# Layer-1 window loop: attention-input transpose moved one window ahead and the query projection moved to the first piece

A Trainium2 kernel in raw Bass, reviewed for correctness before it was run.

## The reference

~~~python
import numpy as np
import jax
import jax.numpy as jnp
def _softmax(x, axis=-1):
    return jax.nn.softmax(x, axis=axis)
def _gelu(x):
    return jax.nn.gelu(x, approximate=True)
def _silu(x):
    return jax.nn.silu(x)
def _sigmoid(x):
    return jax.nn.sigmoid(x)
def _layernorm(x, axis=-1, eps=1e-05):
    m = jnp.mean(x, axis=axis, keepdims=True)
    v = jnp.var(x, axis=axis, keepdims=True)
    return (x - m) / jnp.sqrt(v + eps)
def _scatter_add(tgt, idx, src, axis=0):
    return tgt.at[idx].add(src)
def _segment_sum(src, seg, n):
    return jax.ops.segment_sum(src, seg, n)
kernel_name = 'mk_gps_d1_gnn_r8_fda3bc'
def setup_inputs(seed: int=0):
    np.random.seed(seed)
    _w = jnp.asarray
    def _rec_inputs():
        import jax
        import jax.numpy as jnp
        _gk = jax.random.key(seed)
        x = -0.000124 + 1 * jax.random.normal(jax.random.fold_in(_gk, 1), (6250, 256), jnp.float32)
        src = jax.random.randint(jax.random.fold_in(_gk, 2), (200000,), 0, 6250, jnp.int32)
        dst = jax.random.randint(jax.random.fold_in(_gk, 3), (200000,), 0, 6250, jnp.int32)
        _o = jnp.argsort(dst, stable=True)
        src = src[_o]
        dst = dst[_o]
        edge_weight = jax.random.uniform(jax.random.fold_in(_gk, 12), (200000,), jnp.float32, 0.0, 0.999999)
        return (x, src, dst, edge_weight)
    x, src, dst, edge_weight = _rec_inputs()
    def _L0_gnn_setup():
        import jax, jax.numpy as jnp
        import numpy as np
        N_NODES = 18870
        N_EDGES = 150000
        DIM = 256
        EPS = 1e-05
        def _layer_norm(x, g, b):
            mu = jnp.mean(x, axis=-1, keepdims=True)
            var = jnp.mean(jnp.square(x - mu), axis=-1, keepdims=True)
            return (x - mu) * jax.lax.rsqrt(var + EPS) * g + b
        def _gcn_conv(x, edge_index, edge_weight, W, b):
            n = x.shape[0]
            row, col = (edge_index[0], edge_index[1])
            loop = jnp.arange(n, dtype=row.dtype)
            row = jnp.concatenate([row, loop])
            col = jnp.concatenate([col, loop])
            ew = jnp.concatenate([edge_weight, jnp.ones((n,), dtype=x.dtype)])
            deg = jax.ops.segment_sum(ew, col, num_segments=n)
            dis = jnp.where(deg > 0, jax.lax.rsqrt(jnp.where(deg > 0, deg, 1.0)), 0.0)
            norm = dis[row] * ew * dis[col]
            h = x @ W.T
            msg = h[row] * norm[:, None]
            out = jax.ops.segment_sum(msg, col, num_segments=n)
            return out + b
        def _block(x, edge_index, edge_weight, g, bln, W, b):
            h = _layer_norm(x, g, bln)
            h = _gcn_conv(h, edge_index, edge_weight, W, b)
            h = jax.nn.relu(h)
            return x + h
        key = jax.random.key(seed)
        ks = jax.random.split(key, 8)
        s = 0.05
        return {'x': jax.random.normal(ks[0], (N_NODES, DIM), dtype=jnp.float32), 'edge_index': jax.random.randint(ks[1], (2, N_EDGES), 0, N_NODES, dtype=jnp.int64) if jax.config.jax_enable_x64 else jax.random.randint(ks[1], (2, N_EDGES), 0, N_NODES).astype(jnp.int32), 'edge_weight': jax.random.uniform(ks[2], (N_EDGES,), dtype=jnp.float32), 'ln6_g': jnp.ones((DIM,), jnp.float32), 'ln6_b': jnp.zeros((DIM,), jnp.float32), 'W6': jax.random.normal(ks[3], (DIM, DIM), jnp.float32) * s, 'b6': jnp.zeros((DIM,), jnp.float32), 'ln7_g': jnp.ones((DIM,), jnp.float32), 'ln7_b': jnp.zeros((DIM,), jnp.float32), 'W7': jax.random.normal(ks[4], (DIM, DIM), jnp.float32) * s, 'b7': jnp.zeros((DIM,), jnp.float32), 'Wp': jax.random.normal(ks[5], (DIM, DIM), jnp.float32) * s, 'bp': jnp.zeros((DIM,), jnp.float32)}
    _L0_gnn_all = _L0_gnn_setup()
    _L0_gnn_in = {k: v for k, v in _L0_gnn_all.items() if k in ('ln6_g', 'ln6_b', 'W6', 'b6', 'ln7_g', 'ln7_b', 'W7', 'b7', 'Wp', 'bp')}
    del _L0_gnn_all
    def _L0_mix_setup():
        import jax, jax.numpy as jnp
        import numpy as np
        NHEAD = 8
        ATT_EPS = 1e-06
        LN_EPS = 1e-05
        def _layernorm(x, g, b):
            mu = jnp.mean(x, axis=-1, keepdims=True)
            var = jnp.mean(jnp.square(x - mu), axis=-1, keepdims=True)
            return (x - mu) * jax.lax.rsqrt(var + LN_EPS) * g + b
        key = jax.random.key(seed)
        ks = jax.random.split(key, 7)
        N, L, C = (4, 2048, 256)
        s = 1.0 / np.sqrt(C)
        return {'x': jax.random.normal(ks[0], (N, L, C), jnp.float32), 'Wq': jax.random.normal(ks[1], (C, C), jnp.float32) * s, 'Wk': jax.random.normal(ks[2], (C, C), jnp.float32) * s, 'Wv': jax.random.normal(ks[3], (C, C), jnp.float32) * s, 'Wm': jax.random.normal(ks[4], (C, C), jnp.float32) * s, 'W1': jax.random.normal(ks[5], (2 * C, 2 * C), jnp.float32) * (1.0 / np.sqrt(2 * C)), 'W2': jax.random.normal(ks[6], (2 * C, C), jnp.float32) * (1.0 / np.sqrt(2 * C)), 'g1': jnp.ones((C,), jnp.float32), 'b1': jnp.zeros((C,), jnp.float32), 'g2': jnp.ones((C,), jnp.float32), 'b2': jnp.zeros((C,), jnp.float32)}
    _L0_mix_all = _L0_mix_setup()
    _L0_mix_in = {k: v for k, v in _L0_mix_all.items() if k in ('Wq', 'Wk', 'Wv', 'Wm', 'W1', 'W2', 'g1', 'b1', 'g2', 'b2')}
    del _L0_mix_all
    def _L0_ffn_setup():
        import jax, jax.numpy as jnp
        import numpy as np
        B, S, D, E, H, K = (4, 512, 256, 8, 512, 2)
        key = jax.random.key(seed)
        ks = jax.random.split(key, 6)
        x = jax.random.normal(ks[0], (B, S, D), jnp.float32)
        Wg = jax.random.normal(ks[1], (D, E), jnp.float32) * 0.02
        bg = jnp.zeros((E,), jnp.float32)
        W1 = jax.random.normal(ks[2], (E, D, H), jnp.float32) * 0.02
        b1 = jnp.zeros((E, H), jnp.float32)
        W2 = jax.random.normal(ks[3], (E, H, D), jnp.float32) * 0.02
        b2 = jnp.zeros((E, D), jnp.float32)
        return {'x': x, 'Wg': Wg, 'bg': bg, 'W1': W1, 'b1': b1, 'W2': W2, 'b2': b2}
    _L0_ffn_all = _L0_ffn_setup()
    _L0_ffn_in = {k: v for k, v in _L0_ffn_all.items() if k in ('Wg', 'bg', 'W1', 'b1', 'W2', 'b2')}
    del _L0_ffn_all
    return {'x': x, 'src': src, 'dst': dst, 'edge_weight': edge_weight, 'L0_gnn_ln6_g': _L0_gnn_in['ln6_g'], 'L0_gnn_ln6_b': _L0_gnn_in['ln6_b'], 'L0_gnn_W6': _L0_gnn_in['W6'], 'L0_gnn_b6': _L0_gnn_in['b6'], 'L0_gnn_ln7_g': _L0_gnn_in['ln7_g'], 'L0_gnn_ln7_b': _L0_gnn_in['ln7_b'], 'L0_gnn_W7': _L0_gnn_in['W7'], 'L0_gnn_b7': _L0_gnn_in['b7'], 'L0_gnn_Wp': _L0_gnn_in['Wp'], 'L0_gnn_bp': _L0_gnn_in['bp'], 'L0_mix_Wq': _L0_mix_in['Wq'], 'L0_mix_Wk': _L0_mix_in['Wk'], 'L0_mix_Wv': _L0_mix_in['Wv'], 'L0_mix_Wm': _L0_mix_in['Wm'], 'L0_mix_W1': _L0_mix_in['W1'], 'L0_mix_W2': _L0_mix_in['W2'], 'L0_mix_g1': _L0_mix_in['g1'], 'L0_mix_b1': _L0_mix_in['b1'], 'L0_mix_g2': _L0_mix_in['g2'], 'L0_mix_b2': _L0_mix_in['b2'], 'L0_ffn_Wg': _L0_ffn_in['Wg'], 'L0_ffn_bg': _L0_ffn_in['bg'], 'L0_ffn_W1': _L0_ffn_in['W1'], 'L0_ffn_b1': _L0_ffn_in['b1'], 'L0_ffn_W2': _L0_ffn_in['W2'], 'L0_ffn_b2': _L0_ffn_in['b2']}
def reference(x, src, dst, edge_weight, L0_gnn_ln6_g, L0_gnn_ln6_b, L0_gnn_W6, L0_gnn_b6, L0_gnn_ln7_g, L0_gnn_ln7_b, L0_gnn_W7, L0_gnn_b7, L0_gnn_Wp, L0_gnn_bp, L0_mix_Wq, L0_mix_Wk, L0_mix_Wv, L0_mix_Wm, L0_mix_W1, L0_mix_W2, L0_mix_g1, L0_mix_b1, L0_mix_g2, L0_mix_b2, L0_ffn_Wg, L0_ffn_bg, L0_ffn_W1, L0_ffn_b1, L0_ffn_W2, L0_ffn_b2):
    import jax
    import jax.numpy as jnp
    def _L0_gnn_ref(x, edge_index, edge_weight, ln6_g, ln6_b, W6, b6, ln7_g, ln7_b, W7, b7, Wp, bp):
        import jax, jax.numpy as jnp
        import numpy as np
        N_NODES = 18870
        N_EDGES = 150000
        DIM = 256
        EPS = 1e-05
        def _layer_norm(x, g, b):
            mu = jnp.mean(x, axis=-1, keepdims=True)
            var = jnp.mean(jnp.square(x - mu), axis=-1, keepdims=True)
            return (x - mu) * jax.lax.rsqrt(var + EPS) * g + b
        def _gcn_conv(x, edge_index, edge_weight, W, b):
            n = x.shape[0]
            row, col = (edge_index[0], edge_index[1])
            loop = jnp.arange(n, dtype=row.dtype)
            row = jnp.concatenate([row, loop])
            col = jnp.concatenate([col, loop])
            ew = jnp.concatenate([edge_weight, jnp.ones((n,), dtype=x.dtype)])
            deg = jax.ops.segment_sum(ew, col, num_segments=n)
            dis = jnp.where(deg > 0, jax.lax.rsqrt(jnp.where(deg > 0, deg, 1.0)), 0.0)
            norm = dis[row] * ew * dis[col]
            h = x @ W.T
            msg = h[row] * norm[:, None]
            out = jax.ops.segment_sum(msg, col, num_segments=n)
            return out + b
        def _block(x, edge_index, edge_weight, g, bln, W, b):
            h = _layer_norm(x, g, bln)
            h = _gcn_conv(h, edge_index, edge_weight, W, b)
            h = jax.nn.relu(h)
            return x + h
        x = _block(x, edge_index, edge_weight, ln6_g, ln6_b, W6, b6)
        x = _block(x, edge_index, edge_weight, ln7_g, ln7_b, W7, b7)
        return x @ Wp.T + bp
    def _L0_mix_ref(x, Wq, Wk, Wv, Wm, W1, W2, g1, b1, g2, b2):
        import jax, jax.numpy as jnp
        import numpy as np
        NHEAD = 8
        ATT_EPS = 1e-06
        LN_EPS = 1e-05
        def _layernorm(x, g, b):
            mu = jnp.mean(x, axis=-1, keepdims=True)
            var = jnp.mean(jnp.square(x - mu), axis=-1, keepdims=True)
            return (x - mu) * jax.lax.rsqrt(var + LN_EPS) * g + b
        N, L, C = x.shape
        H = NHEAD
        D = C // H
        q = (x @ Wq).reshape(N, L, H, D)
        k = (x @ Wk).reshape(N, L, H, D)
        v = (x @ Wv).reshape(N, L, H, D)
        Q = jax.nn.elu(q) + 1.0
        K = jax.nn.elu(k) + 1.0
        v = v / L
        KV = jnp.einsum('nshd,nshv->nhdv', K, v)
        Z = 1.0 / (jnp.einsum('nlhd,nhd->nlh', Q, K.sum(axis=1)) + ATT_EPS)
        msg = jnp.einsum('nlhd,nhdv,nlh->nlhv', Q, KV, Z) * L
        msg = msg.reshape(N, L, C) @ Wm
        msg = _layernorm(msg, g1, b1)
        h = jnp.concatenate([x, msg], axis=-1) @ W1
        h = jax.nn.relu(h) @ W2
        msg = _layernorm(h, g2, b2)
        return x + msg
    def _L0_ffn_ref(x, Wg, bg, W1, b1, W2, b2):
        import jax, jax.numpy as jnp
        import numpy as np
        B, S, D, E, H, K = (4, 512, 256, 8, 512, 2)
        Bv, Sv, Dv = x.shape
        gate_scores = x @ Wg + bg
        _, idx = jax.lax.top_k(gate_scores, K)
        mask = jax.nn.one_hot(idx, E, dtype=x.dtype).sum(axis=-2)
        xf = x.reshape(-1, Dv)
        mf = mask.reshape(-1, E)
        h = jax.nn.gelu(jnp.einsum('td,edh->teh', xf, W1) + b1[None], approximate=False)
        y = jnp.einsum('teh,ehd->ted', h, W2) + b2[None]
        out = jnp.einsum('ted,te->td', y, mf)
        return out.reshape(Bv, Sv, Dv)
    edge_index = jnp.stack([src, dst])
    xn = _layernorm(x, axis=-1)
    x = x + _L0_gnn_ref(xn, edge_index, edge_weight, L0_gnn_ln6_g, L0_gnn_ln6_b, L0_gnn_W6, L0_gnn_b6, L0_gnn_ln7_g, L0_gnn_ln7_b, L0_gnn_W7, L0_gnn_b7, L0_gnn_Wp, L0_gnn_bp) + _L0_mix_ref(xn[None], L0_mix_Wq, L0_mix_Wk, L0_mix_Wv, L0_mix_Wm, L0_mix_W1, L0_mix_W2, L0_mix_g1, L0_mix_b1, L0_mix_g2, L0_mix_b2)[0]
    x = x + _L0_ffn_ref(_layernorm(x, axis=-1)[None], L0_ffn_Wg, L0_ffn_bg, L0_ffn_W1, L0_ffn_b1, L0_ffn_W2, L0_ffn_b2)[0]
    return x
_drawn_inputs = setup_inputs
def setup_inputs(seed=0):
    import zlib
    import numpy as np
    out = dict(_drawn_inputs(seed))
    spreads = {'L0_gnn_ln6_g': (1.0, 0.6),
     'L0_gnn_ln6_b': (0.0, 0.32),
     'L0_gnn_b6': (0.0, 0.314),
     'L0_gnn_ln7_g': (1.0, 0.6),
     'L0_gnn_ln7_b': (0.0, 0.38),
     'L0_gnn_b7': (0.0, 0.321),
     'L0_gnn_bp': (0.0, 0.1),
     'L0_mix_g1': (1.0, 0.2),
     'L0_mix_b1': (0.0, 0.1),
     'L0_mix_g2': (1.0, 0.2),
     'L0_mix_b2': (0.0, 0.1),
     'L0_ffn_bg': (0.0, 0.1),
     'L0_ffn_b1': (0.0, 0.548),
     'L0_ffn_b2': (0.0, 0.1)}
    factors = {}
    for name, (base, spread) in spreads.items():
        noise = np.random.default_rng([zlib.crc32(name.encode()), seed]).standard_normal(out[name].shape)
        drawn = base * np.exp(spread * noise) if base else spread * noise
        out[name] = jnp.asarray(drawn.astype(out[name].dtype))
    for name, factor in factors.items():
        out[name] = (out[name] * factor).astype(out[name].dtype)
    return out
~~~

## The kernel before

This version passed the check below.

Parts that the change does not touch are left out, as marked.

~~~python
from contextlib import ExitStack
import numpy as np
import concourse.bass as bass
from concourse import mybir
ALU = mybir.AluOpType
ACT = mybir.ActivationFunctionType
AX = mybir.AxisListType
F32 = mybir.dt.float32
I32 = mybir.dt.int32
BF16 = mybir.dt.bfloat16
F16 = mybir.dt.float16
P = 128
N_NODES, N_EDGES, D = 6250, 200000, 256
KB = D // P
W = -(-N_NODES // P)
NCH = -(-N_EDGES // P)
U = 4
PIECES = 8
STATIC = U * PIECES
SLOTS = 16
EARLY = 2, 1
RU = 2
NCOL = -(-(NCH + STATIC + 2 * U) // 8) * 8
RB = -(-NCH // P)
REST_FROM = NCOL
HEADS, HD = 8, 32
HPB = P // HD
NE, HID = 8, 512
HBLK = HID // P
EW_COLS = NE * (KB * HID + HBLK * D)
EW_STEP = -(-EW_COLS // W // 8) * 8
Z_UP, W_UP, H_UP = 1024.0, 1024.0, 256.0
HALVES = ((0, 0), (0, 1), (1, 0))
EPS = 1e-5
ATT_EPS = 1e-6
Q, QN = 4, P // 4
PARTS = 3
XG = 7
H_ACT = 4 * XG
RSQRT_BITS = 0x5F3759DF
NEWTON = 3
LN_LINKS = 5 + 3 * NEWTON
WEIGHT_LOADS = 20
N_CONSTS = 16
# ... lines 45 to 52 left out
def gps_kernel(nc, x, src_cols, dst_cols, ew_cols, dst_rows, vecs, W6T, W7T, WpT, Wq, Wk, Wv, Wm, W1, W2,
               ln_cols, mix_cols, Wg, bg, eW, eb1, eb2, out):
    with ExitStack() as ctx:
        def sb(name, shape, dt=F32):
            return ctx.enter_context(nc.sbuf_tensor(name, shape, dt))
        sems = {}
        class Sems:
            def __getitem__(self, name):
                if name not in sems:
                    sems[name] = ctx.enter_context(nc.semaphore(name))
# ... lines 63 to 65 left out
        xn_d = nc.dram_tensor("xn_d", [(W + 1) * P, D], F32).ap()
        h1_d = nc.dram_tensor("h1_d", [(W + 2) * P, D], F32).ap()
        h2_d = nc.dram_tensor("h2_d", [(W + 2) * P, D], F32).ap()
        x1_d = nc.dram_tensor("x1_d", [(W + 1) * P, D], F32).ap()
        r_d = nc.dram_tensor("r_d", [(W + 1) * P, D], F32).ap()
# ... lines 71 to 118 left out
        xn_keep = sb("xn_keep", [P, D])
        u1 = sb("u1", [P, D]); u2 = sb("u2", [P, D]); u3 = sb("u3", [P, D]); u4 = sb("u4", [P, D]); u5 = sb("u5", [P, D])
        u6 = sb("u6", [P, D]); u7 = sb("u7", [P, D]); u8 = sb("u8", [P, D])
        vx = sb("vx", [P, KB, P + 1])
# ... lines 123 to 129 left out
        bank = [ctx.enter_context(nc.psum_tensor(f"bank{i}", [P, 512], F32)) for i in range(8)]
# ... lines 131 to 183 left out
        def _(sp):
# ... lines 185 to 193 left out
                n += 1
            for i in range(5):
                sp.dma_start(vec[:, i, :], vecs[i:i + 1, :].to_broadcast([P, D])).then_inc(s["weights_in"], 16)
                n += 1
            with nc.allow_non_contiguous_dma(reason="a few columns"):
                sp.dma_start(lncol[:, :, :], ln_cols).then_inc(s["weights_in"], 16)
                sp.dma_start(mixcol[:, :, :], mix_cols).then_inc(s["weights_in"], 16)
                sp.dma_start(wg[:, :, :], Wg.rearrange("(k p) n -> p k n", p=P)).then_inc(s["weights_in"], 16)
                sp.dma_start(bgr[:, :], bg.to_broadcast([P, NE])).then_inc(s["weights_in"], 16)
                sp.dma_start(eb1c[:, :, :], eb1).then_inc(s["weights_in"], 16)
                sp.dma_start(eb2r[:, :], eb2).then_inc(s["weights_in"], 16)
                n += 6
            assert n == WEIGHT_LOADS
            sp.wait_ge(s["consts"], N_CONSTS)
            for table, b in ((xn_d, W), (h1_d, 0), (h1_d, W + 1), (h2_d, W + 1), (x1_d, W), (r_d, 0)):
                sp.dma_start(rows(table, b), zero_tile[:, :]).then_inc(s["blank_out"], 16)
            def tile(t, b):
                r0 = sp.snap(t * P) if not isinstance(t, int) else t * P
                sp.wait_ge(s["xn_done"], t + 1)
                sp.dma_start(xn_d[bass.ds(r0, P), :], t_b[b][:, :]).then_inc(s[f"xn_out{b}"], 16)
            tile(0, 0)
            with sp.Fori(0, (W - 1) // 2) as p:
                tile(2 * p + 1, 1)
                tile(2 * p + 2, 0)
            sp.wait_ge(s["dis_set"], 1)
            for q in range(Q):
                sp.dma_start(dis[q * QN:(q + 1) * QN, 1:W + 1], dis_q[:, q, :]).then_inc(s["dis_in"], 16)
            for n in range(W // XG):
                mine = n % 2 == 0
                g = n // 2 if mine else H_ACT // XG + n // 2
                sp.wait_ge(s["h_dve" if mine else "h_act"], (n // 2 + 1) * XG)
                sp.dma_start(h1_d[(g * XG + 1) * P:((g + 1) * XG + 1) * P, :].rearrange("(t p) d -> p t d", p=P),
                             xh[:, g * XG:(g + 1) * XG, :]).then_inc(s["h1_out"], 16)
            sp.wait_ge(s["blank_out"], 16 * 6)
            sp.wait_ge(s["kv_acc"], W)
            sp.wait_ge(s["h1_out"], 16 * (W // XG))
            for b in range(2):
                sp.wait_ge(s[f"xn_out{b}"], 16 * ((W + 1 - b) // 2))
            sp.sem_inc(s["table1"], 1)
            sp.dma_start(hself[:, :], rows(h1_d, 1)).then_inc(s["self_in"], 16)
            sp.dma_start(u1[:, :], rows(xn_d, 0)).then_inc(s["xn_in"], 16)
            with sp.Fori(0, W) as w:
                here, after, after2 = sp.snap(w * P), sp.snap((w + 1) * P), sp.snap((w + 2) * P)
                piece = sp.snap(w * EW_STEP)
                sp.wait_ge(s["ew_low"], w)
                sp.dma_start(ew_in[:, :], eW[:, bass.ds(piece, EW_STEP)]).then_inc(s["experts_in"], 16)
                sp.wait_ge(s["self_used"], w + 1)
                sp.dma_start(hself[:, :], h1_d[bass.ds(after2, P), :]).then_inc(s["self_in"], 16)
                sp.wait_ge(s["r_done"], w)
                sp.dma_start(u2[:, :], x[bass.ds(here, P), :]).then_inc(s["x_again"], 16)
                sp.wait_ge(s["xn1_tp"], w + 1)
                sp.wait_ge(s["xn_kept"], w + 1)
                sp.dma_start(u1[:, :], xn_d[bass.ds(after, P), :]).then_inc(s["xn_in"], 16)
                sp.wait_ge(s["h2_done"], w + 1)
                sp.dma_start(h2_d[bass.ds(here, P), :], u4[:, :]).then_inc(s["h2_out"], 16)
                sp.wait_ge(s["x1_done"], w + 1)
                sp.dma_start(x1_d[bass.ds(here, P), :], u5[:, :]).then_inc(s["x1_out"], 16)
                sp.wait_ge(s["r_done"], w + 1)
                sp.dma_start(r_d[bass.ds(after, P), :], u6[:, :]).then_inc(s["r_out"], 16)
            sp.wait_ge(s["h2_done"], W + 1)
            sp.dma_start(rows(h2_d, W), u4[:, :]).then_inc(s["h2_out"], 16)
            sp.wait_ge(s["h2_out"], 16 * (W + 1))
            sp.wait_ge(s["x1_out"], 16 * W)
            sp.wait_ge(s["r_out"], 16 * W)
            sp.wait_ge(s["self_in"], 16 * (W + 1))
            sp.wait_ge(s["xn_in"], 16 * (W + 1))
            sp.sem_inc(s["table2"], 1)
            sp.dma_start(hself[:, :], rows(h2_d, 1)).then_inc(s["self2_in"], 16)
            sp.dma_start(u1[:, :], rows(x1_d, 0)).then_inc(s["x1_in"], 16)
            def out_tile(w):
                sp.wait_ge(s["facc"], (NE + 1) * (w + 1))
                sp.dma_start(rows(out, w), u8[:, :]).then_inc(s["out_stored"], 16)
            def r_tile(w):
                sp.wait_ge(s["x3_done"], w)
                sp.dma_start(u2[:, :], rows(r_d, w)).then_inc(s["r_in"], 16)
            with sp.Fori(0, W) as w:
                here, nxt, nxt2 = sp.snap(w * P), sp.snap((w + 1) * P), sp.snap((w + 2) * P)
                sp.wait_ge(s["x3_done"], w)
                sp.dma_start(u2[:, :], r_d[bass.ds(here, P), :]).then_inc(s["r_in"], 16)
                sp.wait_ge(s["acc2_read"], w + 1)
                sp.dma_start(hself[:, :], h2_d[bass.ds(nxt2, P), :]).then_inc(s["self2_in"], 16)
                sp.wait_ge(s["x2_done"], w + 2)
                sp.dma_start(u1[:, :], x1_d[bass.ds(nxt, P), :]).then_inc(s["x1_in"], 16)
                sp.wait_ge(s["facc"], (NE + 1) * (w + 1))
                sp.dma_start(out[bass.ds(here, P), :], u8[:, :]).then_inc(s["out_stored"], 16)
            r_tile(W)
            out_tile(W)
            out_tile(W + 1)
            sp.wait_ge(s["out_stored"], 16 * (W + 2))
            sp.wait_ge(s["self2_in"], 16 * (W + 1))
            sp.wait_ge(s["x1_in"], 16 * (W + 1))
        @block.gpsimd
        def _(pool):
            c = s["consts"]
            n = 0
            def const(ins):
                nonlocal n
                n += 1
                ins.then_inc(c, 1)
            const(pool.memset(ident[:, :], 0.0))
            const(pool.memset(ones_row[:, :], 1.0))
            const(pool.memset(zero_tile[:, :], 0.0))
            const(pool.memset(headmask[:, :], 1.0))
            const(pool.memset(valid[:, :], 1.0))
            const(pool.memset(lowtri[:, :, :], 1.0))
            const(pool.iota(iota_p[:, :], [[1, P]], channel_multiplier=0, allow_small_or_imprecise_dtypes=True))
            const(pool.iota(iota_q[:, :], [[1, Q * W]], channel_multiplier=0, allow_small_or_imprecise_dtypes=True))
            const(pool.memset(win_first[:, W:W + 1], 0.0))
            const(pool.iota(win_first[:, 0:W], [[P, W]], channel_multiplier=0, allow_small_or_imprecise_dtypes=True))
            const(pool.iota(chunk_id[:, :], [[P, RB]], channel_multiplier=1, allow_small_or_imprecise_dtypes=True))
            pool.wait_ge(c, n)
            const(pool.affine_select(out=ident[:, :], in_=ident[:, :], compare_op=ALU.not_equal, fill=1.0, base=0,
                                     pattern=[[-1, P]], channel_multiplier=1))
            const(pool.affine_select(out=valid[:, :], in_=valid[:, :], compare_op=ALU.is_ge, fill=0.0,
                                     base=N_NODES - 1, pattern=[[-P, W]], channel_multiplier=-1))
            const(pool.affine_select(out=headmask[:, :], in_=headmask[:, :], compare_op=ALU.is_ge, fill=0.0,
                                     base=0, pattern=[[-HD, HPB]], channel_multiplier=1))
            const(pool.affine_select(out=lowtri[:, :, :], in_=lowtri[:, :, :], compare_op=ALU.is_ge, fill=0.0,
                                     base=-1, pattern=[[1, NE], [-1, NE]], channel_multiplier=0))
            pool.wait_ge(c, n)
            const(pool.affine_select(out=headmask[:, :], in_=headmask[:, :], compare_op=ALU.is_ge, fill=0.0,
                                     base=HD - 1, pattern=[[HD, HPB]], channel_multiplier=-1))
            assert n == N_CONSTS
            pool.wait_ge(s["range_parts"], 2)
            pool.partition_all_reduce(range_all, range_part, P, bass.bass_isa.ReduceOp.max).then_inc(s["range_max"], 1)
            def gathers(layer, table):
                pool.wait_ge(s[f"table{layer + 1}"], 1)
                def groups(w, some):
                    for n in range(some.start * U, some.stop * U):
                        slot = n % SLOTS
                        if n % U == 0:
                            pool.wait_ge(s["idx_set"], layer * W * STATIC + w * STATIC + n + U)
                            pool.sem_inc(s["pool_gate"], 1)
# ... lines 327 to 350 left out
        def _(act):
# ... lines 352 to 394 left out
            with act.Fori(0, W) as w:
                act.wait_ge(s["xn1_tp"], w + 1)
                act.wait_ge(s["hh_ps"], w)
                act.copy(xT[:, :, :], half(5)).then_inc(s["xn1T_set"], 1)
                act.wait_ge(s["q_min"], w + 1)
                act.activation(t_a[1][:, :], t_a[0][:, :], ACT.Exp).then_inc(s["q_exp"], 1)
                act.wait_ge(s["x1_done"], w)
                act.copy(xn_keep[:, :], u1[:, :]).then_inc(s["xn_kept"], 1)
                act.wait_ge(s["experts_in"], 16 * (w + 1))
                act.activation(ew_part[0][:, bass.ds(w * EW_STEP, EW_STEP)], ew_in[:, :], ACT.Copy,
# ... lines 405 to 410 left out
                act.wait_ge(s["mn_tp"], w + 1)
                act.copy(nT[:, :, :], half(5)).then_inc(s["mnT_set"], 1)
                act.wait_ge(s["hh_ps"], w + 1)
                act.wait_ge(s["y1_ps"], w)
# ... lines 415 to 473 left out
        def _(dve):
# ... lines 475 to 613 left out
            def keys(t):
# ... lines 615 to 619 left out
                dve.wait_ge(s["kv_acc"], t)
                dve.scalar_tensor_tensor(out=u1[:, :], in0=wide(3), scalar=0.0, in1=u3[:, :], op0=ALU.max,
                                         op1=ALU.add).then_inc(s["k_done"], 1)
            degrees_rest(*degrees(0, 0, first_column(dve, 0))[0])
# ... lines 624 to 638 left out
            ch.link(dve.tensor_scalar(deg, deg_q[:, :], 1.0, None, ALU.add))
            ch.link(dve.tensor_scalar(pos, deg, 0.0, None, ALU.is_gt))
            ch.link(dve.tensor_scalar(deg, deg, float(np.finfo(np.float32).tiny), None, ALU.max))
            inv_sqrt(dve, ch, deg, t1, y, t2)
            dve.memset(dis[:, 0:1], 0.0)
            dve.tensor_tensor(dis_q[:, :, :].rearrange("p q w -> p w q"), y.rearrange("p (w q) -> p w q", q=Q),
                              pos.rearrange("p (w q) -> p w q", q=Q), ALU.mult).then_inc(s["dis_set"], 1)
            dve.wait_ge(s["dis_in"], 16 * Q)
            dve.wait_ge(s["h_set"], W)
            with dve.Fori(0, H_ACT) as t:
                row = xh[:, bass.ds(t, 1), :].rearrange("p a b -> p (a b)")
                dve.tensor_scalar(row, row, dis[:, bass.ds(t + 1, 1)], None, ALU.mult).then_inc(s["h_dve"], 1)
            dve.wait_ge(s["kv_acc"], W)
            for k in range(KB):
                dve.tensor_tensor(kvx[:, k, 0:P].rearrange("p (h d) -> p h d", h=HPB),
                                  bank[5 + k][:, 0:P].rearrange("p (h d) -> p h d", h=HPB),
                                  headmask[:, :].unsqueeze(2).to_broadcast([P, HPB, HD]), ALU.mult)
                last = dve.tensor_scalar(kvx[:, k, P:P + HPB], headmask[:, :], bank[5 + k][:, P:P + 1], None, ALU.mult)
            last.then_inc(s["kvx_set"], 1)
            dve.memset(u3[:, :], 0.0).then_inc(s["z1_done"], 1)
            def scatter_group(v, k, first):
                dve.wait_ge(s["main_used"], v + k * U + U)
                slot = k * U % SLOTS
                dve.tensor_copy(idx_s[:, slot:slot + U], src_row[:, bass.ds(first + k * U, U)]).then_inc(s["idx_set"], U)
                for j in range(U):
                    c = first + (k * U + j)
                    m = dve.tensor_scalar(ss[:, slot + j, :], iw[:, :], dst_f[:, bass.ds(c, 1)],
                                          ew[:, bass.ds(c, 1)], ALU.is_equal, ALU.mult)
                m.then_inc(s["main_set"], U)
            def scatter_rest(lo, end, off):
                with dve.Fori(lo + STATIC, end, RU) as col0:
                    dve.wait_ge(s["rest_used"], col0 + off + RU)
                    dve.tensor_copy(idx_r[:, :], src_row[:, bass.ds(col0, RU)]).then_inc(s["idx_rest_set"], RU)
                    for j in range(RU):
                        m = dve.tensor_scalar(sr[:, j, :], iw_rest[:, :], dst_f[:, bass.ds(col0 + j, 1)],
                                              ew[:, bass.ds(col0 + j, 1)], ALU.is_equal, ALU.mult)
                    m.then_inc(s["rest_set"], RU)
            def set_window(layer, w, node_w):
                dve.tensor_scalar(iw[:, :], iota_p[:, :], win_first[:, bass.ds(node_w, 1)], None,
                                  ALU.add).then_inc(s["iw_set"], 1)
                dve.wait_ge(s["iw_set"], layer * W + w + 1)
            def set_rest(layer, w):
                dve.tensor_scalar(iw_rest[:, :], iota_p[:, :], win_first[:, bass.ds(w, 1)], None,
                                  ALU.add).then_inc(s["iw_rest_set"], 1)
                dve.wait_ge(s["iw_rest_set"], layer * W + w + 1)
            dve.wait_ge(s["tab_set"], 7)
            set_window(0, 0, 0)
            first = first_column(dve, 0)
            for k in range(5):
                scatter_group(0, k, first)
            def window1(w, last=False):
                tc = Chain(dve, s["dve_l1"], 2 * LN_LINKS + 6, w)
                lo = first_column(dve, w)
                v = w * STATIC
                for k in range(PIECES):
                    if k == 3:
                        end, off = end_column(dve, 0, w)
                        first, v_next = first_column(dve, w + 1), (w + 1) * STATIC
                    if k == 5:
                        dve.wait_ge(s["main_set"], v + STATIC)
                        set_window(0, w + 1, w + 1)
                        scatter_group(v_next, 0, first)
                        set_rest(0, w)
                        scatter_rest(lo, end, off)
                    if k == 6:
                        scatter_group(v_next, 1, first)
                    if k == 1:
                        dve.wait_ge(s["q_ps"], w + 1)
                        dve.tensor_scalar(t_a[0][:, :], wide(2), 0.0, None, ALU.min).then_inc(s["q_min"], 1)
                        dve.wait_ge(s["q_exp"], w + 1)
                        dve.wait_ge(s["nd_ps"], w)
                        dve.scalar_tensor_tensor(out=t_b[0][:, :], in0=wide(2), scalar=0.0, in1=t_a[1][:, :],
                                                 op0=ALU.max, op1=ALU.add).then_inc(s["q_done"], 1)
                    if k == 2:
                        dve.wait_ge(s["nd_ps"], w + 1)
                        nd = half(3, P + HPB)
                        tc.link(dve.tensor_scalar(zden[:, :, :], nd[:, :, P:P + HPB], ATT_EPS, None, ALU.add))
                        tc.link(dve.reciprocal(zrec[:, :, :], zden[:, :, :]))
                        dve.wait_ge(s["msg_tp"], w)
                        for kb in range(KB):
                            m = dve.tensor_tensor(
                                u8[:, kb * P:(kb + 1) * P].rearrange("p (h d) -> p h d", h=HPB),
                                nd[:, kb, 0:P].rearrange("p (h d) -> p h d", h=HPB),
                                zrec[:, kb, :].unsqueeze(2).to_broadcast([P, HPB, HD]), ALU.mult)
                        m.then_inc(s["msg_done"], 1)
                    if k == 4:
                        dve.wait_ge(s["m_ps"], w + 1)
                        layer_norm(dve, tc, (wide(4), u7[:, :]))[0].then_inc(s["mn_done"], 1)
                    if k == 6:
                        dve.wait_ge(s["x_again"], 16 * (w + 1))
                        dve.wait_ge(s["xn_kept"], w + 1)
                        tc.link(dve.tensor_tensor(t_c[0][:, :], xn_keep[:, :], u2[:, :], ALU.add))
                        tc.link(dve.tensor_tensor(t_c[0][:, :], t_c[0][:, :], vec[:, 5, :], ALU.add))
                    if k == 5:
                        piece = bass.ds(w * EW_STEP, EW_STEP)
                        dve.wait_ge(s["ew_high"], w + 1)
                        dve.scalar_tensor_tensor(out=ew_part[1][:, piece], in0=ew_in[:, :], scalar=W_UP,
                                                 in1=ew_part[0][:, piece], op0=ALU.mult,
                                                 op1=ALU.subtract).then_inc(s["ew_low"], 1)
                    if k + 5 < PIECES:
                        scatter_group(v, k + 5, lo)
                scatter_group(v_next, 2, first)
                dve.wait_ge(s["rest_used"], end + off + RU)
                dve.scalar_tensor_tensor(out=t_b[1][:, :], in0=acc, scalar=dis[:, bass.ds(w + 1, 1)], in1=vec[:, 0, :],
                                         op0=ALU.mult, op1=ALU.add).then_inc(s["acc_read"], 1)
                scatter_group(v_next, 3, first)
                dve.wait_ge(s["acc_read"], w + 1)
                dve.wait_ge(s["x1_out"], 16 * w)
                dve.scalar_tensor_tensor(out=u5[:, :], in0=t_b[1][:, :], scalar=0.0, in1=xn_keep[:, :], op0=ALU.max,
                                         op1=ALU.add).then_inc(s["x1_done"], 1)
                dve.wait_ge(s["x1_done"], w + 1)
                dve.wait_ge(s["z1_tp"], w + 1)
                dve.wait_ge(s["y1_ps"], w + 1)
                z_ins, y_ins = layer_norm(dve, tc, (u5[:, :], u3[:, :]), (wide(4), t_c[1][:, :]))
                z_ins.then_inc(s["z1_done"], 1)
                tc.link(y_ins)
                if not last:
                    scatter_group(v_next, 4, first)
                tc.link(dve.tensor_tensor(t_c[1][:, :], t_c[1][:, :], vec[:, 3, :], ALU.mult))
                dve.wait_ge(s["r_out"], 16 * w)
                dve.tensor_tensor(u6[:, :], t_c[1][:, :], t_c[0][:, :], ALU.add).then_inc(s["r_done"], 1)
                assert tc.n == tc.per, tc.n
            with dve.Fori(0, W - 1) as w:
                window1(w)
            window1(W - 1, last=True)
            dve.wait_ge(s["x1_out"], 16 * W)
            dve.wait_ge(s["r_out"], 16 * W)
            dve.wait_ge(s["h2_out"], 16 * (W + 1))
            dve.wait_ge(s["z1_tp"], W + 1)
            dve.wait_ge(s["h7_ps"], W + 1)
            dve.memset(u3[:, :], 0.0).then_inc(s["x2_done"], 1)
            dve.memset(u6[:, :], 0.0).then_inc(s["blank_set"], 1)
            dve.memset(mask_n[:, :], 0.0).then_inc(s["blank_set"], 1)
# ... lines 772 to 783 left out
            def window2(w, msgs=True, epilogue=True):
# ... lines 785 to 847 left out
                if msgs:
# ... lines 849 to 855 left out
                    dve.wait_ge(s["x2_tp"], w + 1)
                    dve.scalar_tensor_tensor(out=u3[:, :], in0=u7[:, :], scalar=0.0, in1=u1[:, :], op0=ALU.max,
                                             op1=ALU.add).then_inc(s["x2_done"], 1)
                add_expert(w, NE - 1)
# ... lines 860 to 864 left out
        def _(pe):
# ... lines 866 to 886 left out
            mm(wide(2), ones_row[:, :], hb[:, 0, :], True, True).then_inc(s["hb_ps"], 1)
            def flip(b, src, done):
                for k in range(KB):
                    m = pe.transpose(half(b)[:, k, :], src[:, k * P:(k + 1) * P], ident[:, :])
# ... lines 891 to 897 left out
            def turn(t, b):
                pe.wait_ge(s["xn_done"], t + 1)
                pe.wait_ge(s["xT_set"], t)
                flip(1, t_b[b], s["xn_tp"])
            def degrees(t, b):
                pe.wait_ge(s["deg_set"], t + 1)
                pe.wait_ge(s["deg_read"], t)
                for c in range(STATIC):
                    mm(bank[0][0:QN, 0:PARTS * Q], oh_node[b][:, c, :], oh_w[b][:, c, :, :].rearrange("p a q -> p (a q)"),
                       c == 0, True, skip_group_check=True)
            def degrees_rest(n, base):
                with pe.Fori(0, n, RU) as i:
                    pe.wait_ge(s["deg_rest_set"], base + i + RU)
                    for c in range(RU):
                        m = mm(bank[0][0:QN, 0:PARTS * Q], ohr_node[:, c, :],
                               ohr_w[:, c, :, :].rearrange("p a q -> p (a q)"), False, True, skip_group_check=True)
                    m.then_inc(s["deg_rest_used"], RU)
                mm(bank[2][0:1, 0:1], zero_tile[:, 0:1], zero_tile[:, 0:1], True, True).then_inc(s["deg_ps"], 1)
            def tile(t, following=True):
                pe.wait_ge(s["xT_set"], t + 1)
                pe.wait_ge(s["k_done"], t)
                by_rows(3, xT, wk, s["k_ps"])
                pe.wait_ge(s["v_set"], t)
                by_rows(4, xT, wv, s["v_ps"])
                ranges = rest_table(pe, 0, t + 1) if following else None
                pe.wait_ge(s["h_set"], t)
                by_rows(7, xT, w6, s["h_ps"])
                return ranges
            def kv(t):
                pe.wait_ge(s["k_done"], t + 1)
                pe.wait_ge(s["v_set"], t + 1)
                for k in range(KB):
                    m = mm(bank[5 + k][:, 0:P + 1], u1[:, k * P:(k + 1) * P], vx[:, k, :], False, True,
                           skip_group_check=True)
                m.then_inc(s["kv_acc"], 1)
            pe.wait_ge(s["tab_set"], 7)
            turn(0, 0)
            degrees(0, 0)
            degrees_rest(*rest_table(pe, 0, 0))
            with pe.Fori(0, (W - 1) // 2) as p:
                for b in (1, 0):
                    t = 2 * p + (1 - b)
                    ranges = tile(t)
                    turn(t + 1, b)
                    degrees(t + 1, b)
                    degrees_rest(*ranges)
                    kv(t)
            tile(W - 1, following=False)
            kv(W - 1)
            def messages(turn, v, k, fresh=False):
                pe.wait_ge(s["main_set"], v + k * U + U)
                for n in range(k * U, k * U + U):
                    pe.wait_ge(s[f"main_in{n % SLOTS}"], 16 * (turn * (STATIC // SLOTS) + n // SLOTS + 1))
                    mm(acc, ss[:, n % SLOTS, :], gs[:, n % SLOTS, :], fresh and n == 0, True,
                       skip_group_check=True).then_inc(s["main_used"], 1)
            def rest_messages(n, base):
                with pe.Fori(0, n, RU) as i:
                    pe.wait_ge(s["rest_set"], base + i + (REST_FROM + RU))
                    for j in range(RU):
                        pe.wait_ge(s[f"rest_in{j}"], (base + i) * (16 // RU) + 16)
                        mm(acc, sr[:, j, :], gr[:, j, :], False, True, skip_group_check=True).then_inc(s["rest_used"], 1)
            pe.wait_ge(s["kvx_set"], 1)
            pe.wait_ge(s["tab_set"], 7)
            def next_h_turn(w):
                pe.wait_ge(s["z1_done"], w + 1)
                pe.wait_ge(s["z1T_set"], w)
                flip(1, u3, s["z1_tp"])
            def next_h(w):
                pe.wait_ge(s["z1T_set"], w + 1)
                pe.wait_ge(s["h2_done"], w)
                by_rows(7, zT, w7, s["h7_ps"], bias=hb[:, 1, :])
            with pe.Fori(0, W) as w:
                v = w * STATIC
                pe.wait_ge(s["acc_read"], w)
                pe.wait_ge(s["self_in"], 16 * (w + 1))
                mm(acc, ident[:, :], hself[:, :], True, True).then_inc(s["self_used"], 1)
                for k in range(PIECES):
                    messages(w, v, k)
                    if k == 0:
                        pe.wait_ge(s["xn_in"], 16 * (w + 1))
                        pe.wait_ge(s["mnT_set"], w)
                        flip(5, u1, s["xn1_tp"])
                    if k == 1:
                        pe.wait_ge(s["xn1T_set"], w + 1)
                        pe.wait_ge(s["q_done"], w)
                        for j in range(KB):
                            for i in range(KB):
                                m = mm(half(2)[:, j, :], wq[:, i, j * P:(j + 1) * P], xT[:, i, :], i == 0, i == KB - 1)
                        m.then_inc(s["q_ps"], 1)
                    if k == 2:
                        pe.wait_ge(s["q_done"], w + 1)
                        pe.wait_ge(s["msg_done"], w)
                        for j in range(KB):
                            m = mm(half(3, P + HPB)[:, j, :], t_b[0][:, j * P:(j + 1) * P], kvx[:, j, :], True, True)
                        m.then_inc(s["nd_ps"], 1)
                        next_h_turn(w)
                    if k == 3:
                        pe.wait_ge(s["msg_done"], w + 1)
                        flip(5, u8, s["msg_tp"])
                        next_h(w)
                    if k == 4:
                        pe.wait_ge(s["msgT_set"], w + 1)
                        pe.wait_ge(s["r_done"], w)
                        by_rows(4, mT, wm, s["m_ps"])
                    if k == 5:
                        pe.wait_ge(s["mn_done"], w + 1)
                        flip(5, u7, s["mn_tp"])
                    if k == 6:
                        pe.wait_ge(s["mnT_set"], w + 1)
                        pe.wait_ge(s["hr_done"], HBLK * w)
                        for j in range(HBLK):
                            for i in range(2 * KB):
                                m = mm(bank[6][:, j * P:(j + 1) * P], w1[:, i, j * P:(j + 1) * P],
                                       (xT if i < KB else nT)[:, i % KB, :], i == 0, i == 2 * KB - 1)
                        m.then_inc(s["hh_ps"], 1)
                        n_rest, base = rest_table(pe, 0, w)
                    if k == 7:
                        pe.wait_ge(s["hr_done"], HBLK * (w + 1))
                        for i in range(HBLK):
                            m = mm(wide(4), hT[0][:, i, :], w2[:, i, :], i == 0, i == HBLK - 1)
                        m.then_inc(s["y1_ps"], 1)
                rest_messages(n_rest, base)
            next_h_turn(W)
            next_h(W)
            pe.sem_inc(s["y_ps"], 2)
            pe.wait_ge(s["ew_low"], W)
            pe.wait_ge(s["h2_done"], W + 1)
            def hidden(w, e):
                pe.wait_ge(s["zc_set"], w + 1)
                pe.wait_ge(s["gelu_done"], HBLK * (NE * w + max(e - 1, 0)))
                for j in range(HBLK):
                    for i in range(KB):
                        for a, b in HALVES:
                            m = mm(bank[(6, 2)[e % 2]][:, j * P:(j + 1) * P], ew1[a][:, e, i, j * P:(j + 1) * P],
                                   nT_part[b][:, i, :], i == 0 and (a, b) == HALVES[0],
                                   i == KB - 1 and (a, b) == HALVES[-1])
                m.then_inc(s["hid_ps"], 1)
            def expert_out(w, e):
                pe.wait_ge(s["h_low"], NE * w + e + 1)
                pe.wait_ge(s["facc"], (NE + 1) * w + (e if e >= 2 else 0))
                for i in range(HBLK):
                    for b, a in HALVES:
                        m = mm(wide((7, 5)[e % 2]), hT_part[e % 2][b][:, i, :], ew2[a][:, e, i, :],
                               i == 0 and (b, a) == HALVES[0], i == HBLK - 1 and (b, a) == HALVES[-1])
                m.then_inc(s["y_ps"], 1)
            def window2(w, msgs=True, epilogue=True):
                if msgs:
                    v = (W + w) * STATIC
                    pe.wait_ge(s["acc2_read"], w)
                for k in range(PIECES):
                    if msgs:
                        messages(W + w, v, k, fresh=True)
                    if epilogue and k == 0:
                        pe.wait_ge(s["x2_done"], w + 1)
                        pe.wait_ge(s["zn_set"], w)
                        flip(1, u3, s["x2_tp"])
                    if epilogue and k == 1:
                        pe.wait_ge(s["x2T_set"], w + 1)
                        pe.wait_ge(s["x3b_done"], w)
                        by_rows(4, xT, wp, s["p_ps"])
                    if epilogue and k == 3:
                        pe.wait_ge(s["z3_done"], w + 1)
                        flip(1, u5, s["z3_tp"])
                    if epilogue and k == 4:
                        pe.wait_ge(s["zn_set"], w + 1)
                        pe.wait_ge(s["maskT_set"], w)
                        for i in range(KB):
                            m = mm(bank[3][:, 0:NE], zT[:, i, :], wg[:, i, :], i == 0, i == KB - 1)
                        m.then_inc(s["g_ps"], 1)
                    if epilogue and k == 5:
                        pe.wait_ge(s["mask_done"], w + 1)
                        pe.transpose(bank[3][0:NE, P // 2:P // 2 + P], mask_n[:, :], ident[:, :]).then_inc(s["mt_ps"], 1)
                    if epilogue and k == 6:
                        pe.wait_ge(s["maskT_set"], w + 1)
                        pe.wait_ge(s["x3_done"], w + 1)
                        mm(wide(4), maskT[:, :], eb2r[:, :], True, True).then_inc(s["b2_ps"], 1)
                    hidden(w, k)
                    if msgs and k == 7:
                        rest_messages(n_rest, base)
                    if k:
                        expert_out(w, k - 1)
                    if msgs and k == 6:
                        n_rest, base = rest_table(pe, 1, w)
                expert_out(w, NE - 1)
# ... lines 1082 to 1085 left out
def kernel(**inputs):
# ... lines 1087 to 1115 left out
    args = [nc.dram_tensor(f"in_{n}", v.shape, mybir.dt.from_np(v.dtype), kind="ExternalInput").ap()
            for n, v in arrays.items()]
    out = nc.dram_tensor("out", ((W + 2) * P, D), F32, kind="ExternalOutput").ap()
# ... lines 1119 to 1122 left out
~~~

## The change

The transpose of the normalised input tile for window w+1 is now done near the end of window w, with the first one issued before the loop. ScalarE can then have `xT` ready when a window starts, so the query matmul and the vector work that follows it move from piece 1 to piece 0. The extra transpose issued by the last trip reads the blank tile of `xn_d`. A new wait on the sync queue keeps `u1` from being reloaded for layer 2 before that read is over.

~~~diff
--- before.py
+++ after.py
@@ -256,8 +256,9 @@
             sp.wait_ge(s["x1_out"], 16 * W)
             sp.wait_ge(s["r_out"], 16 * W)
             sp.wait_ge(s["self_in"], 16 * (W + 1))
             sp.wait_ge(s["xn_in"], 16 * (W + 1))
+            sp.wait_ge(s["xn1_tp"], W + 1)
             sp.sem_inc(s["table2"], 1)
             sp.dma_start(hself[:, :], rows(h2_d, 1)).then_inc(s["self2_in"], 16)
             sp.dma_start(u1[:, :], rows(x1_d, 0)).then_inc(s["x1_in"], 16)
             def out_tile(w):
@@ -701,9 +702,9 @@
                         set_rest(0, w)
                         scatter_rest(lo, end, off)
                     if k == 6:
                         scatter_group(v_next, 1, first)
-                    if k == 1:
+                    if k == 0:
                         dve.wait_ge(s["q_ps"], w + 1)
                         dve.tensor_scalar(t_a[0][:, :], wide(2), 0.0, None, ALU.min).then_inc(s["q_min"], 1)
                         dve.wait_ge(s["q_exp"], w + 1)
                         dve.wait_ge(s["nd_ps"], w)
@@ -965,20 +966,18 @@
             def next_h(w):
                 pe.wait_ge(s["z1T_set"], w + 1)
                 pe.wait_ge(s["h2_done"], w)
                 by_rows(7, zT, w7, s["h7_ps"], bias=hb[:, 1, :])
+            pe.wait_ge(s["xn_in"], 16)
+            flip(5, u1, s["xn1_tp"])
             with pe.Fori(0, W) as w:
                 v = w * STATIC
                 pe.wait_ge(s["acc_read"], w)
                 pe.wait_ge(s["self_in"], 16 * (w + 1))
                 mm(acc, ident[:, :], hself[:, :], True, True).then_inc(s["self_used"], 1)
                 for k in range(PIECES):
                     messages(w, v, k)
                     if k == 0:
-                        pe.wait_ge(s["xn_in"], 16 * (w + 1))
-                        pe.wait_ge(s["mnT_set"], w)
-                        flip(5, u1, s["xn1_tp"])
-                    if k == 1:
                         pe.wait_ge(s["xn1T_set"], w + 1)
                         pe.wait_ge(s["q_done"], w)
                         for j in range(KB):
                             for i in range(KB):
@@ -1011,8 +1010,11 @@
                                        (xT if i < KB else nT)[:, i % KB, :], i == 0, i == 2 * KB - 1)
                         m.then_inc(s["hh_ps"], 1)
                         n_rest, base = rest_table(pe, 0, w)
                     if k == 7:
+                        pe.wait_ge(s["xn_in"], 16 * (w + 2))
+                        pe.wait_ge(s["mnT_set"], w + 1)
+                        flip(5, u1, s["xn1_tp"])
                         pe.wait_ge(s["hr_done"], HBLK * (w + 1))
                         for i in range(HBLK):
                             m = mm(wide(4), hT[0][:, i, :], w2[:, i, :], i == 0, i == HBLK - 1)
                         m.then_inc(s["y1_ps"], 1)
~~~

## The check

The check is the build for the chip, then a run in the instruction-level simulator with its race detector on. The run must end, and the outputs must be finite and agree with the reference within bounds. The ways it can end:

A. it passes
B. a data race: two accesses to the same memory (SBUF, PSUM or DRAM) that nothing orders, a PSUM bank conflict among them
C. a semaphore race: a wait that different increments can meet, or an increment or clear that is not ordered with a wait and can change what the wait sees
D. deadlock or hang: instructions wait on each other for ever, whether the build finds the cycle, the simulator stops, or the run times out
E. NaN or inf turns up in an output or on the way
F. wrong values: finite, but they differ from the reference by more than the check allows
G. a read of memory that was never written or still holds another tile's data, or an access out of bounds
H. the build refuses the kernel: no space, an operand or instruction that the hardware rules do not allow, or a check of the builder such as low-precision accumulation
I. the chip stops the program with an error

## The review, before the run

**u1.** This buffer changes hands most.
- The load of tile w+1 in trip w waits for `xn1_tp >= w + 1` and `xn_kept >= w + 1`. The prologue transpose makes `xn1_tp` 1, and trip w's piece 7 makes it w+2. So `w + 1` still means that tile w has been read, and `xn_kept` covers ScalarE's copy of the same tile.
- PE at piece 7 waits for `16 * (w + 2)`, which is exactly the first load plus trips 0..w. The next load needs `xn1_tp >= w + 2`, which comes from that very transpose. Only one `xn_in` DMA is ever in flight, so partial increments cannot mix.
- ScalarE's `act.copy(xn_keep[:, :], u1[:, :])` in trip w is ordered after tile w's load through `xn1_tp >= w + 1`, because the matching transpose waited for `16 * (w + 1)`.

**Last trip.** At w = W-1 = 48, PE waits for 16*50 = 800. The sync queue issues 1 + 49 = 50 loads, so this is met. The tile read is block W of `xn_d`, which has (W+1)*P rows and is blanked from `zero_tile`, so it is finite and in bounds. `xn1_tp` ends at 50, and the new `sp.wait_ge(s["xn1_tp"], W + 1)` precedes the layer-2 load into `u1`. Without that wait the load would race with the transpose.

**Bank 5.**
- The prologue writes it after `pe.wait_ge(s["kvx_set"], 1)`, so VectorE has finished reading the kv sums in banks 5 and 6.
- Piece 7 writes after `mnT_set >= w + 1`, so ScalarE has copied `nT` out.
- The next write is the `msg_tp` flip at piece 3 of window w+1, after PE has waited at piece 0 for `xn1T_set >= w + 2`.
- The unused final transpose is overwritten later by PE's own `expert_out`, in PE order.

**xT.** ScalarE waits for `hh_ps >= w` before overwriting it, and `hh` at piece 6 is its last reader in a window. At w = 0 the earlier readers in `tile(W - 1)` precede the prologue flip on PE.

**Query path.** Bank 2 is guarded by `q_done >= w`. `t_a[0]` is guarded by `q_exp`, and `t_b[0]` by `nd_ps >= w`. At window 0, `t_b[0]` was the source of the `xn_out` stores. The sync queue waits for those before issuing the load that PE's prologue waits on, so `q_ps` carries that ordering to VectorE. No chained link moved, so `tc.n` is unchanged.

**Deadlock.** This deserves the least trust, namely the new wait `xn_in >= 16 * (w + 2)` at piece 7.
- The load needs `ew_low >= w`, `self_used >= w + 1`, `r_done >= w` and `xn_kept >= w + 1`.
- The first and third come from VectorE's window w-1. That window ends with `scatter_group(v_next, 4, first)`, which at most needs PE's `messages(w, v, 0)`. PE passes that before any new wait.
- `xn_kept` needs `q_exp` and `x1_done >= w`, both earlier than piece 5 of window w.
- VectorE may sit in `scatter_rest` at piece 5 until PE reaches `rest_messages` after piece 7. None of the four conditions depends on VectorE getting past that point. The sync queue's `h2_done`, `x1_done` and `r_done` waits for window w stand after the load.

VectorE at piece 0 now blocks on `q_ps >= w + 1` before scatter group 5. PE needs only group 0 for this, scattered in the previous window, plus `xn1T_set` from ScalarE's first step of trip w. Groups 1 to 4 are also already scattered, so PE can run on. The end of ScalarE's trip w-1 is partly outside the shown text. The visible waits there ask for PE results of window w-1 or earlier, not for VectorE work of window w.

**Build and numerics.** There are no new shapes, dtypes or buffers, and one more loop-index expression on PE. The arithmetic and its operands are the same.

Chances: A 91%, B 3%, C 1%, D 3%, E 0.3%, F 0.7%, G 0.3%, H 0.5%, I 0.2%.

Forecast: A

## The result

The version passed the check.

## Which parts matter

Each of these was run through the same check:

- the change without its part at lines 260 to 260 (from `sp.sem_inc(s["table2"], 1)`) of the kernel before: passed the check
- the change without its part at lines 977 to 980 (from `pe.wait_ge(s["xn_in"], 16 * (w + 1))`) of the kernel before: failed with a data race ("PsumBankConflict: PSUM bank conflict (core 0): PE WRITE(bank5) and the earlier Activation READ(bank5) both use PSUM bank 5, partitions 0-31, and nothing orders them: the earlier instruction is Activation instruction #267 and engine PE is only synchronized with Activation instructions through #266. Two engines may not access one 2048-byte PSUM bank within the same 32-partition quadrant at the same time, reads included and whether or not their bytes overlap (here partitions 0-127 on Activation and 0-127 on PE): the bank is one single-ported RAM per partiti")
- the change without its part at lines 1015 to 1015 (from `pe.wait_ge(s["hr_done"], HBLK * (w + 1))`) of the kernel before: deadlocked ("DeadlockException: Deadlock detected! / simulate(): machine quiescent with 6 timeline(s) still parked — deadlock: /   core 0 I-1086: parked on SemWait { wait: SyncWait { sync_type: semaphore, id: 123, ant_name: Some("xn1_tp"), wait_mode: sem_ge_reg, wait_value: None, wait_reg: Some("Activation_tmp_1083") }, receive_overhead_ns: 4 }")

## Why

The passing run shows that the schedule builds, ends, has no detected race and stays within bounds. The part-removal runs settle some of the ordering. The rest is read from the code.

**Bank 5, the riskiest place.** PE's transposes write it, and ScalarE reads it through `half(5)`.
- In the new order, every `xn1_tp` transpose but the last, whose result ScalarE's loop does not copy, is followed on PE by `pe.wait_ge(s["xn1T_set"], w + 1)` at piece 0, before bank 5 is written again. That wait covers ScalarE's `act.copy(xT[:, :, :], half(5))`.
- With lines 977 to 980 of the kernel before kept, the old piece-0 transpose stands between the prologue transpose and that wait. Counted at w = 0, it needs only `xn_in >= 16` and `mnT_set >= 0`, so neither wait orders it after ScalarE's copy of the prologue result.
- That run failed with a PSUM bank conflict on bank 5, PE write against an Activation read, as this reading predicts. The tool text gives no trip.
- At piece 7, `mnT_set >= w + 1` protects ScalarE's copy into `nT`. PE already waits for the same value at piece 6 before the `hh` matmuls, so a slip to `w` there should do no harm (not run).

**The count of `xn1_tp`.** The prologue gives 1, and each trip's piece 7 adds 1. ScalarE and the sync queue both wait for `w + 1` in trip w.
- With the piece-7 part left out, only the prologue increments the semaphore.
- ScalarE's first wait of trip 0, `act.wait_ge(s["xn1_tp"], w + 1)`, is met. In trip 1 it needs 2, which no instruction supplies. PE, once in trip 1, stands at piece 0 behind `xn1T_set >= 2`.
- The run deadlocked with a register-valued wait on `xn1_tp` parked, its register named `Activation_tmp_1083`. The message lists this one of six parked timelines, so the other five are not shown.

**`u1` and `xn_in`.** PE waits for `16 * (w + 2)`: one load before the loop plus those of trips 0..w. The last trip needs 16 * 50 = 800, and exactly 50 loads are issued. A slip to `w + 1` would let PE transpose `u1` while its load may still be running (not run). The extra tile is block W of `xn_d`, blanked from `zero_tile`.

**Deadlock through the longer wait.** The load for tile w+1 stands before the sync queue's `h2_done`, `x1_done` and `r_done >= w + 1` waits. It needs `ew_low >= w` and `r_done >= w` from VectorE's previous window. It also needs `self_used >= w + 1` and `xn_kept >= w + 1`, which come early in window w. None of them needs piece 7 of window w, and the passing run agrees.

**The added sync wait appears redundant.** Without `sp.wait_ge(s["xn1_tp"], W + 1)` the kernel also passed. The likely cover is the older `sp.wait_ge(s["h2_done"], W + 1)`. PE issues `next_h(W)` after the loop, so after the last transpose, and matmuls finish in program order. The line that increments `h2_done` is left out above, so this chain is inferred.

**Not settled.** Neither the prologue transpose nor VectorE's move from `k == 1` to `k == 0` was removed alone. No run shows the change in speed.

## On a chip

No chip run and no timing is shown, so whether the earlier transpose shortens a window is open. The order on bank 5 matters there too: the PSUM page of the Trainium skill says that the hardware neither arbitrates nor stalls such a collision, but raises an error and can return wrong data.

## The review in hindsight

The forecast was right. The deciding steps were the `xn1_tp` count (1 from the prologue, w+2 after piece 7) and the bank 5 item, where PE waits for `xn1T_set` before it writes the bank again. The two failing runs broke at just these places.

One sentence was wrong: "Without that wait the load would race with the transpose." The run without that wait passed. The review judged the new line alone and did not ask what the waits above it already implied. `sp.wait_ge(s["h2_done"], W + 1)` stands earlier on the same queue, and PE's `next_h(W)`, which feeds it as far as the shown code tells, comes after the loop and so after the last transpose.

The review's statement that piece 7 writes bank 5 after `mnT_set >= w + 1` is right; it does not mention that piece 6 already holds PE for the same value. Neither point touches the forecast.

## What to carry to other kernels

When a producer is moved one trip ahead, recount its semaphore with the prologue increment included, and check the consumer's first two trips and the last one. Taking out the old producer is as much a part of the move as adding the new one: here the leftover transpose wrote a PSUM bank with nothing to order it after another engine's read, and a missing new one left a wait that nothing met. Before calling an added wait necessary, look for earlier waits on the same queue that already imply it.
